# A change to a kernel

A Trainium2 kernel in raw Bass. Each change is traced through the code before it is run; then its result is given, and at the end why.

## The inputs

From the reference program:

~~~python
kernel_name = 'mk_macaron_d1_jaxref_r2_d80416'
_drawn_inputs = setup_inputs
def setup_inputs(seed: int=0):
    np.random.seed(seed)
    _w = jnp.asarray
    def _L0_attn_setup():
        import jax, jax.numpy as jnp
        import numpy as np
        BSZ, T, D, N, R = (2, 1024, 1024, 16, 128)
        key = jax.random.key(seed)
        ks = jax.random.split(key, 5)
        x = jax.random.normal(ks[0], (BSZ, T, D), dtype=jnp.float32)
        W_xproj = jax.random.normal(ks[1], (R + 2 * N, D), dtype=jnp.float32) * 0.02
        W_dt = jax.random.normal(ks[2], (D, R), dtype=jnp.float32) * 0.02
        b_dt = jnp.exp(jax.random.uniform(ks[3], (D,), minval=np.log(0.001), maxval=np.log(0.1)).astype(jnp.float32))
        A_log = jax.random.normal(ks[4], (D, N), dtype=jnp.float32) * 0.01
        D_param = jnp.ones((D,), dtype=jnp.float32)
        return {'x': x, 'W_xproj': W_xproj, 'W_dt': W_dt, 'b_dt': b_dt, 'A_log': A_log, 'D_param': D_param}
    _L0_attn_in = _L0_attn_setup()
    def _L0_ffn_setup():
        import jax, jax.numpy as jnp
        import numpy as np
        TOPK = 4
        key = jax.random.key(seed)
        k_x, k_a, k_b, k_w, k_bias = jax.random.split(key, 5)
        b, s, h, j, a, r = (4, 1024, 1024, 1024, 64, 16)
        x = jax.random.normal(k_x, (b, s, h), dtype=jnp.float32)
        A = jax.random.normal(k_a, (a, r, h), dtype=jnp.float32) * 0.02
        B = jax.random.normal(k_b, (a, j, r), dtype=jnp.float32) * 0.02
        W = jax.random.normal(k_w, (j, h), dtype=jnp.float32) * 0.02
        bias = jax.random.normal(k_bias, (j,), dtype=jnp.float32) * 0.02
        return {'x': x, 'A': A, 'B': B, 'W': W, 'bias': bias}
    _L0_ffn_in = _L0_ffn_setup()
    _d = {'L0_attn_x': _L0_attn_in['x'], 'L0_attn_W_xproj': _L0_attn_in['W_xproj'], 'L0_attn_W_dt': _L0_attn_in['W_dt'], 'L0_attn_b_dt': _L0_attn_in['b_dt'], 'L0_attn_A_log': _L0_attn_in['A_log'], 'L0_attn_D_param': _L0_attn_in['D_param'], 'L0_ffn_A': _L0_ffn_in['A'], 'L0_ffn_B': _L0_ffn_in['B'], 'L0_ffn_W': _L0_ffn_in['W'], 'L0_ffn_bias': _L0_ffn_in['bias']}
    _x0 = _d['L0_attn_x']
    _d['L0_attn_x'] = jax.random.normal(jax.random.fold_in(jax.random.key(seed), 1), (2, 2048, 1024), dtype=_x0.dtype)
    del _x0
    return _d
def setup_inputs(seed=0):
    import zlib
    import numpy as np
    out = dict(_drawn_inputs(seed))
    spreads = {'L0_attn_D_param': (1.0, 0.2)}
    factors = {'L0_attn_b_dt': 5.578, 'L0_attn_A_log': 8.0, 'L0_ffn_A': 3.11, 'L0_ffn_bias': 3.66}
    for name, (base, spread) in spreads.items():
        noise = np.random.default_rng([zlib.crc32(name.encode()), seed]).standard_normal(out[name].shape)
        drawn = base * np.exp(spread * noise) if base else spread * noise
        out[name] = jnp.asarray(drawn.astype(out[name].dtype))
    for name, factor in factors.items():
        out[name] = (out[name] * factor).astype(out[name].dtype)
    return out
~~~

## The kernel

This version passes the check below.

~~~python
import concourse.bass as bass
from concourse import mybir
from contextlib import ExitStack
P = 128
NG = 32
TOPK = 4
EPS = 1e-5
X_SCALE = 1024.0
V_SCALE = 2.0 ** -21
NH = 4
NPR = 3
NXT = 3
LEAD = 14
MIX_END = 48
SCAN0 = 5
SCAN1 = 58
class Unit:
    def __init__(self, u, kind, n):
        self.u, self.kind, self.p, self.h = u, kind, u % 2, u // 2
        self.w = n if kind == 1 else None
        self.v = n if kind == 2 else None
        self.slots = []
        self.zs = {}
        self.after = None
        self.f1s, self.f2s, self.z_end = 0, 0, 0
def plan(NF, NCH, KD):
    NSL = NCH * NG + 3
    slot_unit, first = {}, 0
    for u in range(SCAN0, SCAN1):
        last = (u + 1 - SCAN0) * (NCH * NG) // (SCAN1 - SCAN0)
        for n in range(first, last):
            slot_unit[n] = (u, n - first)
        first = last
    for n in range(3):
        slot_unit[NCH * NG + n] = (SCAN1, n)
    us, w, v = [], 0, 0
    for u in range(2 * NF):
        mixed = (u - LEAD + 1) * (NF - LEAD) // (MIX_END - LEAD) + LEAD
        ready = v < NF and slot_unit[(v // 4 + 1) * NG + 2][0] <= u - 2
        if w < NF and (u < LEAD or w < mixed or not ready):
            us.append(Unit(u, 1, w)); w += 1
        else:
            assert ready, u
            us.append(Unit(u, 2, v)); v += 1
    f1_at = [a.u for a in us if a.kind == 1]
    for n in range(NSL):
        us[slot_unit[n][0]].slots.append(n)
    NTL = NCH * KD
    prev = (0, 0)
    for t in range(NTL):
        s = 4 * t - 6
        u, i = slot_unit[s] if s >= 0 else (SCAN0 - 1, 3)
        at = (SCAN0 - 1, 2) if t == 0 else (u, 0) if i == 0 else (u, 1) if i < 3 else (u + 1, 0)
        assert at > prev, (t, at, prev)
        if t % KD == 0:
            f = f1_at[4 * (t // KD) + 3]
            assert at[0] >= f + 2 or (at[0] == f + 1 and at[1] == 2), (t, at, f)
        us[at[0]].zs[at[1]] = t
        prev = at
    f1s = f2s = zs = 0
    for a, b in zip(us, us[1:] + [None]):
        a.after = b
        f1s += a.kind == 1
        f2s += a.kind == 2
        zs += len(a.zs)
        a.f1s, a.f2s, a.z_end = f1s, f2s, zs
    return us
def build(nc, x, AT, BT, WT, bias, WxT, WdtT, b_dt, A_log, D_par, out):
    f32, f16, bf16, i32 = mybir.dt.float32, mybir.dt.float16, mybir.dt.bfloat16, mybir.dt.int32
    ALU, ACT, AX = mybir.AluOpType, mybir.ActivationFunctionType, mybir.AxisListType
    RMAX = bass.bass_isa.ReduceOp.max
    BSZ, T, D = x.shape
    KD = D // P
    R16 = 16
    NE = AT.shape[1] // R16
    NS = 16
    NN = 4
    NJ = P // NN
    RX = WdtT.shape[0]
    NX = WxT.shape[1]
    NTOK = BSZ * T
    NF = NTOK // P
    CT = 4 * P
    NCH = NTOK // CT
    CB = NCH // BSZ
    HF = D // 2
    KB = KD // 2
    NGRP = NCH * NG
    x_r = x.rearrange("b t d -> (b t) d")
    out_r = out.rearrange("b t d -> (b t) d")
    x2_d = nc.dram_tensor("x2_scratch", (NTOK, D), f32, kind="Internal").ap()
    xnT_d = nc.dram_tensor("xnT_scratch", (NTOK, D), f32, kind="Internal").ap()
    yT_d = nc.dram_tensor("yT_scratch", (NTOK, D), f32, kind="Internal").ap()
    dr_d = nc.dram_tensor("delta_rank_scratch", (NTOK, P), f32, kind="Internal").ap()
    bc_d = nc.dram_tensor("bc_scratch", (2 * NS, NTOK), f32, kind="Internal").ap()
    dd_d = nc.dram_tensor("delta_scratch", (NCH * D * 2, CT), f32, kind="Internal").ap()
    xnT_u = xnT_d.rearrange("(u p) (k t) -> p u k t", p=P, t=P)
    yT_u = yT_d.rearrange("(u p) (k t) -> p u k t", p=P, t=P)
    dr_u = dr_d.rearrange("(u p) t -> p u t", p=P)
    US = plan(NF, NCH, KD)
    ctx = ExitStack()
    with ctx:
        def sb(name, shape, dt=f32):
            return ctx.enter_context(nc.sbuf_tensor(name, shape, dt))
        def sem(name):
            return ctx.enter_context(nc.semaphore(name))
        wA = sb("wA", [P, 2, KD, D], f16)
        wB = sb("wB", [P, 2, KD, D], f16)
        wW = sb("wW", [P, 2, KD, D], f16)
        wx = sb("wx", [P, KD, NX])
        wdt = sb("wdt", [RX, D])
        mreg = sb("mreg", [P, (4 * NH + 4 * NPR + 8 + NXT + 3) * CT])
        o = 0
        Hr = mreg[:, o:o + 4 * NH * CT].rearrange("p (g s t) -> p g s t", g=NH, s=4); o += 4 * NH * CT
        Dr = mreg[:, o:o + 2 * NPR * CT].rearrange("p (s t) -> p s t", s=2 * NPR); o += 2 * NPR * CT
        Ur = mreg[:, o:o + 2 * NPR * CT].rearrange("p (s t) -> p s t", s=2 * NPR); o += 2 * NPR * CT
        Br = mreg[:, o:o + 4 * CT].rearrange("p (s t) -> p s t", s=4); o += 4 * CT
        Cr = mreg[:, o:o + 4 * CT].rearrange("p (s t) -> p s t", s=4); o += 4 * CT
        xt = mreg[:, o:o + NXT * CT].rearrange("p (s t) -> p s t", s=NXT); o += NXT * CT
        dd = mreg[:, o:o + 2 * CT].rearrange("p (s t) -> p s t", s=2); o += 2 * CT
        drT = mreg[:, o:o + CT]; o += CT
        stage = [mreg[:, n * KD * D:(n + 1) * KD * D].rearrange("p (k n) -> p k n", k=KD) for n in range(2)]
        xin = sb("xin", [P, 2, D])
        xn = sb("xn", [P, D])
        auxs = sb("auxs", [P, D])
        auxs3 = auxs[:, :].rearrange("p (k t) -> p k t", k=KD)
        xT = sb("xT", [P, 2, KD, P], f16)
        sel = sb("sel", [P, D])
        sel3 = sel[:, :].rearrange("p (a r) -> p a r", r=R16)
        un = sel[:, :].bitcast(f16).rearrange("p (c a r) -> p c a r", c=2, r=R16)
        un2 = sel[:, :].bitcast(f16).rearrange("p (c k q) -> p c k q", c=2, k=KD)
        uT = sb("uT", [P, 2, KD, P], f16)
        auxy = uT[:, :, :, :].rearrange("p c k t -> p (c k t)").bitcast(f32).rearrange("p (k t) -> p k t", k=KD)
        drs = auxs[:, 0:P]
        bcs = auxs[:, P:2 * P]
        brow = sb("brow", [P, D], bf16)
        onesb = sb("onesb", [P, P], bf16)
        idf = sb("idf", [P, P])
        idh = sb("idh", [P, P], f16)
        Em = sb("Em", [P, NJ])
        nA = sb("nA", [P, P])
        hst = sb("hst", [P, P])
        bdt = sb("bdt", [P, KD])
        Dp = sb("Dp", [P, KD])
        n2 = sb("n2", [P, NE + 4])
        n2m = sb("n2m", [P, NE + 4])
        top = sb("top", [P, 8])
        mask = sb("mask", [P, NE])
        vh0 = sb("vh0", [P, R16], f16)
        amx = sb("amx", [P, 4])
        amr = sb("amr", [P, 4])
        sc = sb("sc", [P, 16])
        cst = sb("cst", [P, 4])
        lnb = {n: {k: sb(f"{n}_{k}", [P, w]) for k, w in
                   (("st", 12), ("mv", 2), ("ve", 1), ("r0", 1), ("t", 1), ("r", 1), ("nm", 1))} for n in ("ln1", "ln2")}
        def pb(name, shape, dt=f32):
            return ctx.enter_context(nc.psum_tensor(name, shape, dt))
        pv = pb("pv", [P, 2, HF])
        po = pb("po", [P, 2, HF])
        pt = pb("pt", [P, HF])
        pA = pb("pA", [P, 2, CT])
        py = pb("py", [P, CT])
        pth = (pt[:, :].bitcast(f16), pv[:, 0, :].bitcast(f16))
        ptn = (pv[:, 0, :], pt[:, :])
        pj = pv[:, 0, :]
        pvs = pv[:, 0, 0:R16]
        pvl = pv[:, 0, R16:2 * R16]
        pz = pv[:, 1, :]
        s_wld = [sem(f"s_wld{n}") for n in range(3)]
        s_cst = sem("s_cst"); s_idz = sem("s_idz"); s_id = sem("s_id"); s_amx = sem("s_amx"); s_amr = sem("s_amr")
        s_scl = sem("s_scl"); s_whi = sem("s_whi"); s_wlo = sem("s_wlo"); s_bp = sem("s_bp"); s_bmv = sem("s_bmv")
        s_nA = sem("s_nA"); s_set = sem("s_set"); s_eps = sem("s_eps")
        s_ldx = [sem(f"s_ldx{n}") for n in range(2)]
        s_ldy = sem("s_ldy")
        s_stx = [sem(f"s_stx{n}") for n in range(2)]
        s_stn = sem("s_stn"); s_stp = sem("s_stp"); s_std = sem("s_std")
        s_mv = sem("s_mv"); s_xn = sem("s_xn")
        s_xT = sem("s_xT"); s_xhi = sem("s_xhi"); s_xlo = sem("s_xlo")
        s_vec = sem("s_vec"); s_sq = sem("s_sq"); s_n2 = sem("s_n2"); s_mk = sem("s_mk"); s_gm = sem("s_gm")
        s_u = sem("s_u"); s_uT = sem("s_uT"); s_uc = sem("s_uc")
        s_out = sem("s_out"); s_res = sem("s_res")
        s_mv2 = sem("s_mv2"); s_xn2 = sem("s_xn2")
        s_nT = sem("s_nT"); s_nc = sem("s_nc"); s_pj = sem("s_pj"); s_pc = sem("s_pc")
        s_yT = sem("s_yT"); s_ya = sem("s_ya")
        s_ldr = sem("s_ldr")
        s_ldb = [sem(f"s_ldb{n}") for n in range(4)]; s_ldc = [sem(f"s_ldc{n}") for n in range(4)]
        s_ldt = [sem(f"s_ldt{n}") for n in range(NXT)]; s_sty = [sem(f"s_sty{n}") for n in range(NXT)]
        s_ldd = [sem(f"s_ldd{n}") for n in range(NPR)]; s_ldu = [sem(f"s_ldu{n}") for n in range(NPR)]
        s_z = sem("s_z"); s_l = sem("s_l"); s_du = sem("s_du"); s_dc = sem("s_dc")
        s_dA = sem("s_dA"); s_sc = sem("s_sc"); s_sv = sem("s_sv"); s_bm = sem("s_bm"); s_cm = sem("s_cm")
        s_e = sem("s_e"); s_y = sem("s_y")
        block = ctx.enter_context(nc.Block())
        def column(i):
            return 16 * (i // 16 % KD) + i % 16
        def slot_of(a, n):
            return a.slots[n] if n < len(a.slots) else None
        def blocks_in(a):
            groups = [g for g in a.slots if g < NGRP]
            return (4 * groups[0], 4 * len(groups)) if groups else (0, 0)
        @block.sync
        def _(sp):
            sp.dma_start(stage[0], AT.rearrange("(k p) n -> p k n", p=P)).then_inc(s_wld[0], 16)
            sp.dma_start(stage[1], WT.rearrange("(k p) n -> p k n", p=P)).then_inc(s_wld[2], 16)
            sp.dma_start(bdt[:, :], b_dt).then_inc(s_cst, 16)
            sp.dma_start(Dp[:, :], D_par).then_inc(s_cst, 16)
            sp.dma_start(nA[:, :], A_log).then_inc(s_cst, 16)
            sp.dma_start(wx[:, :, :], WxT.rearrange("(k p) n -> p k n", p=P)).then_inc(s_cst, 16)
            sp.dma_start(wdt[:, :], WdtT).then_inc(s_cst, 16)
            sp.dma_start(uT[0:1, :, :, :].rearrange("p c k t -> p (c k t)").bitcast(f32), bias).then_inc(s_cst, 16)
            sp.dma_start(xin[:, 0, :], x_r[0:P, :]).then_inc(s_ldx[0], 16)
            sp.wait_ge(s_whi, 1)
            sp.wait_ge(s_wlo, 1)
            sp.dma_start(stage[0], BT.rearrange("(k p) n -> p k n", p=P)).then_inc(s_wld[1], 16)
            sp.wait_ge(s_bp, 1)
            for n in range(2):
                sp.dma_start(brow[n + 1:n + 2, :], auxs[0:1, n * HF:(n + 1) * HF].bitcast(bf16)).then_inc(s_bmv, 16)
            def pieces(a):
                return a.rearrange("p (u t) -> p u t", t=P)
            def load_y(b, a):
                if b.kind == 2:
                    row = b.v * P
                    sp.wait_ge(s_out, a.u * 2 + 2)
                    for n in range(NXT):
                        sp.wait_ge(s_sty[n], 16 * len(range(n, (b.v // 4 + 1) * KD, NXT)))
                    src = yT_d[row:row + P, :].rearrange("p (k t) -> p k t", t=P)
                    sp.dma_start(auxy, src).then_inc(s_ldy, 16)
            def load_x(b, a):
                sp.wait_ge(s_stx[b.p], b.h * 16)
                sp.wait_ge(s_xn2, a.f1s - (a.kind == 1))
                row = (b.w if b.kind == 1 else b.v) * P
                sp.dma_start(xin[:, b.p, :], (x_r if b.kind == 1 else x2_d)[row:row + P, :]).then_inc(s_ldx[b.p], 16)
            def pair_of(t, what, h):
                rows = dd_d[(2 * t + what) * P:(2 * t + what + 1) * P, :].rearrange("(j s) t -> j (s t)", s=4)
                return rows[:, 2 * h * CT:2 * (h + 1) * CT].unsqueeze(1).broadcast_to([NJ, NN, 2 * CT])
            def spread_delta(t, h):
                n = 2 * t + h
                sp.wait_ge(s_std, 32 * (t + 1))
                sp.wait_ge(s_dA, max(16 * (t - 1) - (2 if h else 0) + (16 if h else 0), 0) if n >= NPR else 0)
                dst = Dr[:, 2 * (n % NPR):2 * (n % NPR) + 2, :].rearrange("p s t -> p (s t)")
                sp.dma_start(dst, pair_of(t, 0, h)).then_inc(s_ldd[n % NPR], 16)
            def spread_inputs(t, h):
                n = 2 * t + h
                sp.wait_ge(s_std, 32 * (t + 1))
                sp.wait_ge(s_bm, (8 * (t - 1) if h == 0 else 8 * t - 1) if n >= NPR else 0)
                dst = Ur[:, 2 * (n % NPR):2 * (n % NPR) + 2, :].rearrange("p s t -> p (s t)")
                sp.dma_start(dst, pair_of(t, 1, h)).then_inc(s_ldu[n % NPR], 16)
            def spread_b(q, g):
                sp.wait_ge(s_stp, 32 * (4 * q + 4))
                sp.wait_ge(s_bm, 2 * max(NG * q - 4 + g + 1, 0) if q else 0)
                src = bc_d[NN * g:NN * (g + 1), q * CT:(q + 1) * CT].unsqueeze(0).broadcast_to([NJ, NN, CT])
                sp.dma_start(Br[:, g, :], src).then_inc(s_ldb[g], 16)
            def spread_c(q, g):
                sp.wait_ge(s_stp, 32 * (4 * q + 4))
                sp.wait_ge(s_cm, NG * q - 4 + g + 1 if q else 0)
                src = bc_d[NS + NN * g:NS + NN * (g + 1), q * CT:(q + 1) * CT].unsqueeze(0).broadcast_to([NJ, NN, CT])
                sp.dma_start(Cr[:, g, :], src).then_inc(s_ldc[g], 16)
            def load_ranks(q):
                sp.wait_ge(s_stp, 32 * (4 * q + 4))
                sp.wait_ge(s_z, KD * q)
                sp.dma_start(pieces(drT), dr_u[:, 4 * q:4 * q + 4, :]).then_inc(s_ldr, 16)
            def load_tile(t):
                q, k = t // KD, t % KD
                if k == 0:
                    load_ranks(q)
                sp.wait_ge(s_stn, 16 * (4 * q + 4))
                sp.wait_ge(s_sty[t % NXT], 16 * (t // NXT))
                sp.dma_start(pieces(xt[:, t % NXT, :]), xnT_u[:, 4 * q:4 * q + 4, k, :]).then_inc(s_ldt[t % NXT], 16)
            def store_tile(t):
                q, k = t // KD, t % KD
                sp.wait_ge(s_y, t + 1)
                sp.dma_start(yT_u[:, 4 * q:4 * q + 4, k, :], pieces(xt[:, t % NXT, :])).then_inc(s_sty[t % NXT], 16)
            def slot(a, n):
                G = slot_of(a, n)
                if G is None:
                    return
                t = G // 4 + 1
                if G % 4 == 2:
                    if t < NGRP // 4:
                        spread_inputs(t, 0)
                        spread_inputs(t, 1)
                        spread_delta(t, 0)
                    if t >= 2:
                        store_tile(t - 2)
                if G % 4 == 3 and t < NGRP // 4:
                    spread_delta(t, 1)
                if G % NG >= 28 and G // NG + 1 < NCH:
                    spread_b(G // NG + 1, G % NG - 28)
                if (G - 30) % NG < 4 and 30 <= G < NGRP - 2:
                    spread_c((G - 30) // NG + 1, (G - 30) % NG)
            def unit(l, a, b):
                late = l if l and l.kind == 1 else None
                slot(a, 0)
                if 0 in a.zs:
                    load_tile(a.zs[0])
                if b:
                    load_x(b, a)
                if late:
                    sp.wait_ge(s_nc, late.w * 2 + 2)
                    sp.dma_start(xnT_d[late.w * P:(late.w + 1) * P, :], auxs[:, :]).then_inc(s_stn, 16)
                slot(a, 1)
                slot(a, 2)
                if 1 in a.zs:
                    load_tile(a.zs[1])
                if late:
                    sp.wait_ge(s_pc, late.w + 1)
                    sp.dma_start(dr_d[late.w * P:(late.w + 1) * P, :], drs).then_inc(s_stp, 16)
                    sp.dma_start(bc_d[:, late.w * P:(late.w + 1) * P], bcs[P - 2 * NS:P, :]).then_inc(s_stp, 16)
                if a.u == SCAN0 - 1:
                    load_tile(a.zs[2])
                    for g in range(4):
                        spread_b(0, g)
                        spread_c(0, g)
                slot(a, 3)
                slot(a, 4)
                if b and b.after:
                    load_y(b.after, a)
                sp.wait_ge(s_res, a.u * 2 + 2)
                dst = (x2_d if a.kind == 1 else out_r)[(a.w if a.kind == 1 else a.v) * P:, :][0:P, :]
                sp.dma_start(dst, xin[:, a.p, :]).then_inc(s_stx[a.p], 16)
                if a.u == SCAN0 - 1:
                    for h in range(2):
                        spread_inputs(0, h)
                        spread_delta(0, h)
            for l, a in zip([None] + US, US):
                unit(l, a, a.after)
            for n in range(2):
                sp.wait_ge(s_stx[n], 16 * NF)
        @block.gpsimd
        def _(pool):
            pool.memset(idf[:, :], 0.0).then_inc(s_idz, 1)
            pool.memset(idh[:, :], 0.0).then_inc(s_idz, 1)
            pool.wait_ge(s_idz, 2)
            for m in (idf, idh):
                pool.affine_select(out=m[:, :], in_=m[:, :], compare_op=ALU.not_equal, fill=1.0, base=0,
                                   pattern=[[-1, P]], channel_multiplier=1).then_inc(s_id, 1)
            pool.memset(onesb[:, :], 1.0).then_inc(s_id, 1)
            for n in range(3):
                pool.wait_ge(s_amx, n + 1)
                pool.partition_all_reduce(amr[:, n:n + 1], amx[:, n:n + 1], P, RMAX).then_inc(s_amr, 1)
            def times_b(G):
                t, g = G // 4, G % 4
                pool.wait_ge(s_e, max(G - NH + 1, 0))
                pool.wait_ge(s_ldb[g], 16 * (G // NG + 1))
                b = Br[:, g, :].unsqueeze(1)
                pair = [(2 * t + h) % NPR for h in range(2)]
                if g in (1, 2) and pair[0] < pair[1]:
                    u = Ur[:, 2 * pair[0]:2 * pair[0] + 4, :]
                    pool.tensor_tensor(Hr[:, G % NH, :, :], u, b.broadcast_to([P, 4, CT]), ALU.mult).then_inc(s_bm, 2)
                    return
                for h in range(2):
                    pool.wait_ge(s_ldu[pair[h]], 16 * ((2 * t + h) // NPR + 1))
                    u = Ur[:, 2 * pair[h]:2 * pair[h] + 2, :]
                    pool.tensor_tensor(Hr[:, G % NH, 2 * h:2 * h + 2, :], u, b.broadcast_to([P, 2, CT]),
                                       ALU.mult).then_inc(s_bm, 1)
            def times_c(G):
                g = G % 4
                pool.wait_ge(s_sv, G + 1)
                pool.wait_ge(s_ldc[g], 16 * (G // NG + 1))
                h = Hr[:, G % NH, :, :]
                pool.tensor_tensor(h, h, Cr[:, g, :].unsqueeze(1).broadcast_to([P, 4, CT]), ALU.mult).then_inc(s_cm, 1)
            times_b(0)
            times_b(1)
            for G in range(NGRP):
                if G + 2 < NGRP:
                    times_b(G + 2)
                times_c(G)
        @block.tensor
        def _(pe):
            pe.wait_ge(s_id, 3)
            def blocks(dst, src, sem_done, idt):
                for k in range(KB):
                    last = nc.tensor.transpose(dst[:, k * P:(k + 1) * P], src(k), idt)
                last.then_inc(sem_done, 1)
            def product(dst, lhs, w, nb, third, first, stop):
                if third < 2:
                    for k in range(third * KB, (third + 1) * KB):
                        for wb in range(2):
                            last = nc.tensor.matmul(dst, lhs[:, 0, k, :], w[:, wb, k, nb * HF:(nb + 1) * HF],
                                                    start=(first and k == 0 and wb == 0), stop=False)
                else:
                    for k in range(KD):
                        last = nc.tensor.matmul(dst, lhs[:, 1, k, :], w[:, 0, k, nb * HF:(nb + 1) * HF],
                                                start=False, stop=(stop and k == KD - 1))
                return last
            def norm_blocks(b, half):
                if half == 0:
                    pe.wait_ge(s_xn, b.u + 1)
                pe.wait_ge(s_uc, max(b.u * 2 - half, 0))
                blocks(ptn[half], lambda k: xn[:, (half * KB + k) * P:(half * KB + k + 1) * P], s_xT, idf[:, :])
            def y_blocks(b, half):
                if half == 0:
                    pe.wait_ge(s_ldy, b.v * 16 + 16)
                else:
                    pe.wait_ge(s_ya, b.v * 2 + 1)
                blocks(pt, lambda k: auxy[:, half * KB + k, :], s_yT, idf[:, :])
            def experts(b, nb, third):
                if nb == 0 and third != 1:
                    pe.wait_ge(s_xhi, b.u * 2 + 2)
                    pe.wait_ge(s_xlo, b.u * 2 + (1 if third == 0 else 2))
                last = product(pv[:, nb, :], xT, wA, nb, third, True, True)
                if third == 2:
                    last.then_inc(s_vec, 1)
            def base(a, nb, third):
                if third == 0:
                    pe.wait_ge(s_res, max(a.u * 2 - 1 + nb, 0))
                    nc.tensor.matmul(po[:, nb, :], onesb[:, :], brow[:, nb * HF:(nb + 1) * HF], start=True, stop=False)
                product(po[:, nb, :], xT, wW, nb, third, False, False)
            def routed_blocks(a, part):
                pe.wait_ge(s_u, a.u * 2 + 1 + part)
                for k in range(KD):
                    last = nc.tensor.transpose(pth[part][:, k * P:(k + 1) * P], un2[:, part, k, :], idh[:, :])
                last.then_inc(s_uT, 1)
            def routed(a, nb, third):
                if nb == 0 and third != 1:
                    pe.wait_ge(s_uc, a.u * 2 + (1 if third == 0 else 2))
                last = product(po[:, nb, :], uT, wB, nb, third, False, True)
                if third == 2:
                    last.then_inc(s_out, 1)
            def scan_blocks(l, half):
                if half == 0:
                    pe.wait_ge(s_xn2, l.w + 1)
                else:
                    pe.wait_ge(s_nc, l.w * 2 + 1)
                blocks(pt, lambda k: xn[:, (half * KB + k) * P:(half * KB + k + 1) * P], s_nT, idf[:, :])
            def scan_products(a, l):
                pe.wait_ge(s_nc, l.w * 2 + 2)
                pe.wait_ge(s_u, a.u * 2 + 2)
                for n, col in enumerate((0, NX - P)):
                    for k in range(KD):
                        last = nc.tensor.matmul(pj[:, n * P:(n + 1) * P], wx[:, k, col:col + P], auxs3[:, k, :],
                                                start=(k == 0), stop=(k == KD - 1))
                last.then_inc(s_pj, 1)
            def z(a, pos):
                if pos not in a.zs:
                    return
                t = a.zs[pos]
                q, k = t // KD, t % KD
                if k == 0:
                    pe.wait_ge(s_ldr, 16 * (q + 1))
                pe.wait_ge(s_gm, a.u + 1)
                pe.wait_ge(s_dc, t)
                nc.tensor.matmul(pz, wdt[:, k * P:(k + 1) * P], drT, start=True, stop=True).then_inc(s_z, 1)
            def states(a, n):
                G = slot_of(a, n)
                if G is None or G < 2 or G - 2 >= NGRP:
                    return
                G -= 2
                g = G % 4
                pe.wait_ge(s_cm, G + 1)
                if g == 0:
                    pe.wait_ge(s_y, G // 4)
                for s in range(4):
                    last = nc.tensor.matmul(py[32 * s:32 * s + 32, :], Em[:, :], Hr[:, G % NH, s, :],
                                            start=(g == 0), stop=(g == 3), tile_position=(0, 32 * s))
                last.then_inc(s_e, 1)
            def unit(l, a, b):
                late = l if l and l.kind == 1 else None
                y = b if b and b.kind == 2 else None
                base(a, 0, 0)
                base(a, 0, 1)
                if late:
                    scan_blocks(late, 0)
                states(a, 0)
                base(a, 0, 2)
                if late:
                    scan_blocks(late, 1)
                z(a, 0)
                base(a, 1, 0)
                if y:
                    if late:
                        pe.wait_ge(s_nc, late.w * 2 + 2)
                    y_blocks(y, 0)
                base(a, 1, 1)
                if y:
                    y_blocks(y, 1)
                base(a, 1, 2)
                if late:
                    scan_products(a, late)
                states(a, 1)
                if late:
                    pe.wait_ge(s_nc, late.w * 2 + 2)
                if y:
                    pe.wait_ge(s_ya, y.v * 2 + 2)
                routed_blocks(a, 0)
                states(a, 2)
                if late:
                    pe.wait_ge(s_pc, late.w + 1)
                routed_blocks(a, 1)
                routed(a, 0, 0)
                routed(a, 0, 1)
                routed(a, 0, 2)
                z(a, 1)
                routed(a, 1, 0)
                if b:
                    norm_blocks(b, 0)
                routed(a, 1, 1)
                if b:
                    norm_blocks(b, 1)
                routed(a, 1, 2)
                states(a, 3)
                z(a, 2)
                if b:
                    experts(b, 0, 0)
                if b:
                    experts(b, 0, 1)
                if b:
                    experts(b, 0, 2)
                if b:
                    pe.wait_ge(s_dc, a.z_end)
                    experts(b, 1, 0)
                if b:
                    experts(b, 1, 1)
                if b:
                    experts(b, 1, 2)
                states(a, 4)
            pe.wait_ge(s_cst, 16 * 6)
            pe.wait_ge(s_wlo, 3)
            pe.wait_ge(s_whi, 3)
            pe.wait_ge(s_bmv, 32)
            pe.wait_ge(s_set, 1)
            norm_blocks(US[0], 0)
            norm_blocks(US[0], 1)
            for nb in range(2):
                for third in range(3):
                    experts(US[0], nb, third)
            for l, a in zip([None] + US, US):
                unit(l, a, a.after)
        @block.scalar
        def _(act):
            act.preload_act_table_set("natural_log_exp_and_others")
            for n, (w, st, col) in enumerate(((wA, 0, 0), (wB, 0, 1), (wW, 1, 2))):
                act.wait_ge(s_scl, 1 if n == 0 else 2)
                for k in range(KD):
                    last = nc.scalar.activation(w[:, 0, k, :], stage[st][:, k, :], ACT.Identity, scale=sc[:, col:col + 1])
                last.then_inc(s_whi, 1)
            act.wait_ge(s_cst, 16 * 6)
            nc.scalar.activation(nA[:, :], nA[:, :], ACT.Exp).then_inc(s_nA, 1)
            def refine(ln, scale_col):
                t = lnb[ln]
                nc.scalar.activation(t["r0"][:, :], t["mv"][:, 1:2], ACT.Ln, bias=cst[:, 0:1])
                nc.scalar.activation(t["ve"][:, :], t["mv"][:, 1:2], ACT.Identity, bias=cst[:, 0:1])
                nc.scalar.activation(t["nm"][:, :], t["mv"][:, 0:1], ACT.Identity, scale=-1.0)
                act.drain()
                nc.scalar.activation(t["r0"][:, :], t["r0"][:, :], ACT.Exp, scale=-0.5)
                act.drain()
                nc.scalar.activation(t["t"][:, :], t["ve"][:, :], ACT.Identity, scale=t["r0"][:, :])
                act.drain()
                nc.scalar.activation(t["t"][:, :], t["t"][:, :], ACT.Identity, scale=t["r0"][:, :])
                act.drain()
                scale = X_SCALE if scale_col == 1 else 1.0
                nc.scalar.activation(t["t"][:, :], t["t"][:, :], ACT.Identity, scale=-0.5 * scale,
                                     bias=cst[:, scale_col:scale_col + 1])
                act.drain()
                nc.scalar.activation(t["r"][:, :], t["t"][:, :], ACT.Identity, scale=t["r0"][:, :])
                act.drain()
                nc.scalar.activation(t["nm"][:, :], t["nm"][:, :], ACT.Identity, scale=t["r"][:, :])
                act.drain()
            def prepare(b):
                act.wait_ge(s_mv, b.u + 1)
                refine("ln1", 1)
            def normed(b, nT):
                act.wait_ge(s_nT, nT)
                nc.scalar.activation(xn[:, :], xin[:, b.p, :], ACT.Identity, scale=lnb["ln1"]["r"][:, :],
                                     bias=lnb["ln1"]["nm"][:, :]).then_inc(s_xn, 1)
            def high(b, half):
                act.wait_ge(s_xT, b.u * 2 + 1 + half)
                nc.scalar.activation(xT[:, 0, half * KB:(half + 1) * KB, :].rearrange("p k t -> p (k t)"), ptn[half],
                                     ACT.Copy).then_inc(s_xhi, 1)
            def squares(b, nb):
                act.wait_ge(s_vec, b.u * 2 + 1 + nb)
                if nb == 0:
                    act.wait_ge(s_uT, b.u * 2)
                nc.scalar.activation(sel[:, nb * HF:(nb + 1) * HF], pv[:, nb, :], ACT.Square).then_inc(s_sq, 1)
            def chosen(a):
                act.wait_ge(s_n2, a.u + 1)
                nc.scalar.activation(mask[:, :], n2m[:, 0:NE], ACT.Relu, scale=-1.0).then_inc(s_mk, 1)
            def routed_copy(a, part, y_done):
                act.wait_ge(s_uT, a.u * 2 + 1 + part)
                if part == 0:
                    act.wait_ge(s_yT, 2 * y_done)
                nc.scalar.activation(uT[:, part, :, :].rearrange("p k t -> p (k t)"), pth[part], ACT.Copy).then_inc(s_uc, 1)
            def normed2(a, xT_done):
                act.wait_ge(s_mv2, a.w + 1)
                refine("ln2", 2)
                act.wait_ge(s_xT, xT_done)
                nc.scalar.activation(xn[:, :], xin[:, a.p, :], ACT.Identity, scale=lnb["ln2"]["r"][:, :],
                                     bias=lnb["ln2"]["nm"][:, :]).then_inc(s_xn2, 1)
            def scan_input_copies(l, half):
                act.wait_ge(s_nT, l.w * 2 + 1 + half)
                if half == 0:
                    act.wait_ge(s_stp, l.w * 32)
                nc.scalar.activation(auxs[:, half * HF:(half + 1) * HF], pt[:, :], ACT.Copy).then_inc(s_nc, 1)
            def projection_copies(l):
                act.wait_ge(s_pj, l.w + 1)
                act.wait_ge(s_stn, l.w * 16 + 16)
                nc.scalar.activation(drs, pj[:, 0:P], ACT.Copy)
                nc.scalar.activation(bcs[P - 2 * NS:P, :], pj[P - 2 * NS:P, P:2 * P], ACT.Copy)
                act.drain().then_inc(s_pc, 1)
            def magnitudes(a, pos):
                if pos not in a.zs:
                    return
                t = a.zs[pos]
                k = t % KD
                act.wait_ge(s_z, t + 1)
                act.wait_ge(s_std, 32 * t)
                nc.scalar.activation(dd[:, 0, :], pz, ACT.Abs, bias=bdt[:, k:k + 1])
                nc.scalar.activation(dd[:, 1, :], pz, ACT.Relu, bias=bdt[:, k:k + 1])
            def softplus(a, pos):
                if pos not in a.zs:
                    return
                t = a.zs[pos]
                act.drain()
                nc.scalar.activation(dd[:, 0, :], dd[:, 0, :], ACT.Exp, scale=-1.0)
                act.drain()
                nc.scalar.activation(pz, dd[:, 0, :], ACT.Ln, bias=1.0).then_inc(s_l, 1)
            def delta_copy(a, pos):
                if pos in a.zs:
                    act.wait_ge(s_du, a.zs[pos] + 1)
                    nc.scalar.activation(dd[:, 0, :], pz, ACT.Copy).then_inc(s_dc, 1)
            def delta_out(a, pos):
                if pos not in a.zs:
                    return
                t = a.zs[pos]
                act.wait_ge(s_dc, t + 1)
                for n in range(2):
                    dst = dd_d[(2 * t + n) * P:(2 * t + n + 1) * P, :].rearrange("(i s) c -> s i c", s=4)
                    act.dma_start(dst, dd[:, n, :]).then_inc(s_std, 16)
            def decay(i):
                if i >= 4 * NGRP:
                    return
                n = i // 16 * 2 + i % 4 // 2
                act.wait_ge(s_ldd[n % NPR], 16 * (n // NPR + 1))
                act.wait_ge(s_sc, max(i - 1, 0))
                c = column(i)
                nc.scalar.activation(pA[:, i % 2, :], Dr[:, 2 * (n % NPR) + i % 2, :], ACT.Exp, scale=nA[:, c:c + 1]).then_inc(s_dA, 1)
            def unit(l, a, b):
                late = l if l and l.kind == 1 else None
                first, count = blocks_in(a)
                def decays(lo, hi):
                    for i in range(lo, hi):
                        if count and i < count + 2:
                            decay(first + i)
                if a.u == SCAN0:
                    act.wait_ge(s_set, 1)
                    decay(0)
                    decay(1)
                squares(a, 1)
                chosen(a)
                if late:
                    scan_input_copies(late, 0)
                decays(2, 4)
                if late:
                    scan_input_copies(late, 1)
                decays(4, 5)
                magnitudes(a, 0)
                decays(5, 7)
                softplus(a, 0)
                decays(7, 9)
                if late:
                    projection_copies(late)
                decays(9, 10)
                delta_copy(a, 0)
                routed_copy(a, 0, a.f2s + (b is not None and b.kind == 2))
                decays(10, 11)
                delta_out(a, 0)
                routed_copy(a, 1, 0)
                decays(11, 12)
                if b:
                    prepare(b)
                if b:
                    normed(b, 2 * (a.f1s - (a.kind == 1)))
                decays(12, 14)
                magnitudes(a, 1)
                decays(14, 15)
                if b:
                    high(b, 0)
                softplus(a, 1)
                decays(15, 16)
                if b:
                    high(b, 1)
                decays(16, 18)
                delta_copy(a, 1)
                delta_out(a, 1)
                decays(18, 19)
                magnitudes(a, 2)
                softplus(a, 2)
                delta_copy(a, 2)
                delta_out(a, 2)
                if a.kind == 1:
                    normed2(a, a.u * 2 + 4)
                decays(19, 20)
                if b:
                    squares(b, 0)
                decays(20, 22)
            act.wait_ge(s_eps, 1)
            prepare(US[0])
            normed(US[0], 0)
            high(US[0], 0)
            high(US[0], 1)
            squares(US[0], 0)
            for l, a in zip([None] + US, US):
                unit(l, a, a.after)
        @block.vector
        def _(dve):
            V = nc.vector
            V.memset(sc[:, :], 0.0)
            V.memset(brow[:, :], 0.0)
            V.memset(n2[:, NE:NE + 4], -1.0)
            V.memset(cst[:, 3:4], 0.0)
            V.memset(cst[:, 0:1], EPS)
            V.memset(cst[:, 1:2], 1.5 * X_SCALE)
            V.memset(cst[:, 2:3], 1.5).then_inc(s_eps, 1)
            order = ((0, 0, 0), (1, 0, 1), (2, 1, 2))
            dve.drain()
            def largest(n, st, ld):
                dve.wait_ge(s_wld[ld], 16)
                V.tensor_reduce(amx[:, n:n + 1], stage[st].rearrange("p k n -> p (k n)"), AX.X, ALU.max,
                                apply_absolute_value=True).then_inc(s_amx, 1)
            def power(n):
                dve.wait_ge(s_amr, n + 1)
                V.tensor_scalar(sc[:, 8:9].bitcast(i32), amr[:, n:n + 1].bitcast(i32), 0x7F800000, None, ALU.bitwise_and)
                dve.drain()
                V.tensor_scalar(sc[:, 8:9], sc[:, 8:9], 2.0 ** -40, 2.0 ** 40, ALU.max, ALU.min)
                dve.drain()
                V.reciprocal(sc[:, 9:10], sc[:, 8:9])
                dve.drain()
                V.tensor_scalar(sc[:, 4 + n:5 + n], sc[:, 9:10], 2.0 ** 13, None, ALU.mult)
                dve.drain()
            def low(w, st, col, n):
                dve.wait_ge(s_whi, n + 1)
                for k in range(KD):
                    last = V.scalar_tensor_tensor(w[:, 1, k, :], stage[st][:, k, :], sc[:, col:col + 1], w[:, 0, k, :],
                                                  ALU.mult, ALU.subtract)
                last.then_inc(s_wlo, 1)
            largest(*order[0])
            power(0)
            V.tensor_copy(sc[:, 0:1], sc[:, 4:5]).then_inc(s_scl, 1)
            low(wA, 0, 0, 0)
            largest(*order[1])
            largest(*order[2])
            power(1)
            power(2)
            V.tensor_tensor(sc[:, 10:11], sc[:, 4:5], sc[:, 5:6], ALU.mult)
            dve.drain()
            V.tensor_scalar(sc[:, 10:11], sc[:, 10:11], 2.0 ** -7, None, ALU.mult)
            V.tensor_scalar(sc[:, 11:12], sc[:, 6:7], X_SCALE, None, ALU.mult)
            dve.drain()
            V.tensor_tensor(sc[:, 12:13], sc[:, 10:11], sc[:, 11:12], ALU.min)
            V.reciprocal(sc[:, 13:14], sc[:, 4:5])
            dve.drain()
            V.tensor_scalar(sc[:, 1:2], sc[:, 12:13], sc[:, 13:14], 2.0 ** 7, ALU.mult, ALU.mult)
            V.reciprocal(sc[:, 14:15], sc[:, 12:13])
            V.tensor_scalar(sc[:, 2:3], sc[:, 12:13], 1.0 / X_SCALE, None, ALU.mult).then_inc(s_scl, 1)
            dve.drain()
            V.tensor_scalar(sc[:, 3:4], sc[:, 14:15], 0.5, None, ALU.mult)
            dve.wait_ge(s_cst, 16 * 6)
            brw = uT[0:1, :, :, :].rearrange("p c k t -> p (c k t)").bitcast(f32)
            b2, b3 = (auxs[0:1, n * HF:(n + 1) * HF].bitcast(bf16) for n in range(2))
            V.tensor_scalar(xn[0:1, :], brw, sc[0:1, 12:13], None, ALU.mult)
            dve.drain()
            V.tensor_copy(brow[0:1, :], xn[0:1, :])
            dve.drain()
            V.tensor_tensor(xn[0:1, :], xn[0:1, :], brow[0:1, :], ALU.subtract)
            dve.drain()
            V.tensor_copy(b2, xn[0:1, :])
            dve.drain()
            V.tensor_tensor(xn[0:1, :], xn[0:1, :], b2, ALU.subtract)
            dve.drain()
            V.tensor_copy(b3, xn[0:1, :]).then_inc(s_bp, 1)
            low(wB, 0, 1, 1)
            low(wW, 1, 2, 2)
            dve.wait_ge(s_id, 2)
            V.tensor_reduce(Em[:, :], idf[:, :].rearrange("p (j n) -> p j n", n=NN), AX.X, ALU.add)
            dve.wait_ge(s_nA, 1)
            V.tensor_scalar(nA[:, :], nA[:, :], -1.0, None, ALU.mult)
            dve.drain().then_inc(s_set, 1)
            def stats(ln, src, s_done):
                t = lnb[ln]
                for n in range(2):
                    V.bn_stats(t["st"][:, 6 * n:6 * n + 6], src[:, n * HF:(n + 1) * HF])
                dve.drain()
                V.bn_aggr(t["mv"][:, :], t["st"][:, :]).then_inc(s_done, 1)
            def add_y(b, half):
                if half == 0:
                    dve.wait_ge(s_ldx[b.p], b.h * 16 + 16)
                dve.wait_ge(s_yT, b.v * 2 + 1 + half)
                dst = xin[:, b.p, half * HF:(half + 1) * HF]
                V.tensor_tensor(dst, pt[:, :], dst, ALU.add).then_inc(s_ya, 1)
            def unit_stats(b):
                if b.kind == 1:
                    dve.wait_ge(s_ldx[b.p], b.h * 16 + 16)
                else:
                    dve.drain()
                dve.wait_ge(s_xn, b.u)
                stats("ln1", xin[:, b.p, :], s_mv)
            def low_part(b, half):
                dve.wait_ge(s_xhi, b.u * 2 + 1 + half)
                hi = xT[:, 0, half * KB:(half + 1) * KB, :].rearrange("p k t -> p (k t)")
                lo = xT[:, 1, half * KB:(half + 1) * KB, :].rearrange("p k t -> p (k t)")
                V.tensor_tensor(lo, ptn[half], hi, ALU.subtract).then_inc(s_xlo, 1)
            def sums(a, nb):
                dve.wait_ge(s_sq, a.u * 2 + 1 + nb)
                V.tensor_reduce(n2[:, nb * NE // 2:(nb + 1) * NE // 2], sel3[:, nb * NE // 2:(nb + 1) * NE // 2, :],
                                AX.X, ALU.add)
            def choose(a):
                sums(a, 1)
                dve.drain()
                V.max(top[:, :], n2[:, 0:NE])
                dve.drain()
                V.memset(top[:, TOPK:8], -1.0)
                dve.drain()
                dve.wait_ge(s_mk, a.u)
                V.match_replace(out=n2m[:, :], in_to_replace=top[:, :], in_values=n2[:, :], imm_value=-1.0).then_inc(s_n2, 1)
            def gather(a):
                mask_b = mask[:, :].unsqueeze(2).broadcast_to([P, NE, R16])
                dve.wait_ge(s_mk, a.u + 1)
                V.tensor_tensor(sel3, pv[:, :, :].rearrange("p b (a r) -> p (b a) r", r=R16), mask_b,
                                ALU.mult).then_inc(s_gm, 1)
                dve.drain()
                V.tensor_reduce(pvs, sel[:, :].rearrange("p (a r) -> p r a", r=R16), AX.X, ALU.add)
                dve.drain()
                V.tensor_scalar(vh0[:, :], pvs, V_SCALE, None, ALU.mult)
                V.scalar_tensor_tensor(un[:, 0, :, :], mask_b, V_SCALE, pvs.unsqueeze(1).broadcast_to([P, NE, R16]),
                                       ALU.mult, ALU.mult).then_inc(s_u, 1)
                dve.drain()
                V.scalar_tensor_tensor(pvl, pvs, V_SCALE, vh0[:, :], ALU.mult, ALU.subtract)
                dve.drain()
                V.tensor_tensor(un[:, 1, :, :], mask_b, pvl.unsqueeze(1).broadcast_to([P, NE, R16]), ALU.mult).then_inc(s_u, 1)
            def result(a, nb):
                dve.wait_ge(s_out, a.u * 2 + 1 + nb)
                dst = xin[:, a.p, nb * HF:(nb + 1) * HF]
                V.scalar_tensor_tensor(dst, po[:, nb, :], sc[:, 3:4], dst, ALU.mult, ALU.add).then_inc(s_res, 1)
            def delta(a, pos):
                if pos not in a.zs:
                    return
                t = a.zs[pos]
                dve.wait_ge(s_l, t + 1)
                V.tensor_tensor(pz, pz, dd[:, 1, :], ALU.add)
                dve.drain()
                dve.wait_ge(s_ldt[t % NXT], 16 * (t // NXT + 1))
                V.tensor_tensor(dd[:, 1, :], pz, xt[:, t % NXT, :], ALU.mult).then_inc(s_du, 1)
            def scan(i):
                G, s, c = i // 4, i % 4, column(i)
                if s == 0:
                    dve.wait_ge(s_bm, 2 * G + 2)
                    dve.wait_ge(s_sv, max(G - NG + 1, 0))
                h = Hr[:, G % NH, s, :]
                before = hst[:, c:c + 1] if G // NG % CB else cst[:, 3:4]
                dve.wait_ge(s_dA, i + 1)
                V.tensor_tensor_scan(h, pA[:, i % 2, :], h, before, ALU.mult, ALU.add).then_inc(s_sc, 1)
                if s == 3:
                    dve.drain()
                    V.tensor_reduce(hst[:, c - 3:c + 1], Hr[:, G % NH, :, CT - 1:CT], AX.X, ALU.add).then_inc(s_sv, 1)
            def sum_up(a, n):
                S = slot_of(a, n)
                if S is None or S < 6 or (S - 6) % 4:
                    return
                t = (S - 6) // 4
                dve.wait_ge(s_e, 4 * t + 4)
                V.scalar_tensor_tensor(xt[:, t % NXT, :], xt[:, t % NXT, :], Dp[:, t % KD:t % KD + 1], py[:, :],
                                       ALU.mult, ALU.add).then_inc(s_y, 1)
            def unit(l, a, b):
                first, count = blocks_in(a)
                def scans(lo, hi):
                    for i in range(lo, hi):
                        if i % 4 == 0:
                            sum_up(a, i // 4)
                        if i < count:
                            scan(first + i)
                choose(a)
                scans(0, 2)
                gather(a)
                scans(2, 4)
                if b and b.kind == 2:
                    add_y(b, 0)
                scans(4, 6)
                if b and b.kind == 2:
                    add_y(b, 1)
                scans(6, 8)
                delta(a, 0)
                scans(8, 9)
                if b:
                    unit_stats(b)
                scans(9, 12)
                result(a, 0)
                scans(12, 14)
                if b:
                    low_part(b, 0)
                scans(14, 17)
                delta(a, 1)
                if b:
                    low_part(b, 1)
                result(a, 1)
                delta(a, 2)
                if a.kind == 1:
                    dve.drain()
                    dve.wait_ge(s_xn2, a.w)
                    stats("ln2", xin[:, a.p, :], s_mv2)
                scans(17, 20)
                if b:
                    sums(b, 0)
            unit_stats(US[0])
            low_part(US[0], 0)
            low_part(US[0], 1)
            sums(US[0], 0)
            for l, a in zip([None] + US, US):
                unit(l, a, a.after)
def kernel(L0_attn_x, L0_attn_W_xproj, L0_attn_W_dt, L0_attn_b_dt, L0_attn_A_log, L0_attn_D_param,
           L0_ffn_A, L0_ffn_B, L0_ffn_W, L0_ffn_bias):
    import numpy as np
    import concourse.bacc as bacc
    from concourse.bass_utils import run_bass_kernel_spmd
    c = np.ascontiguousarray
    x = np.asarray(L0_attn_x)
    D = x.shape[2]
    A, B, W = np.asarray(L0_ffn_A), np.asarray(L0_ffn_B), np.asarray(L0_ffn_W)
    blocks = D // P
    arrays = {
        "x": c(x),
        "AT": c(A.reshape(-1, D).T),
        "BT": c(B.transpose(0, 2, 1).reshape(-1, B.shape[1])),
        "WT": c(W.T),
        "bias": c(np.asarray(L0_ffn_bias).reshape(1, -1)),
        "WxT": c(np.asarray(L0_attn_W_xproj).T),
        "WdtT": c(np.asarray(L0_attn_W_dt).T),
        "b_dt": c(np.asarray(L0_attn_b_dt).reshape(blocks, P).T),
        "A_log": c(np.asarray(L0_attn_A_log).reshape(blocks, 4, 32, 4, 4).transpose(2, 4, 0, 3, 1).reshape(P, -1)),
        "D_par": c(np.asarray(L0_attn_D_param).reshape(blocks, P).T),
    }
    nc = bacc.Bacc("TRN2", target_bir_lowering=False, num_devices=1, dynamic_dma_scratch_size=1024)
    args = [nc.dram_tensor(n, a.shape, mybir.dt.from_np(a.dtype), kind="ExternalInput").ap() for n, a in arrays.items()]
    out = nc.dram_tensor("out", x.shape, mybir.dt.float32, kind="ExternalOutput").ap()
    build(nc, *args, out)
    r = run_bass_kernel_spmd(nc, [arrays], core_ids=[0])
    return r.results[0]["out"]
~~~

## The check

Each version is built for the chip and then run in the instruction-level simulator with its race detector on. The run must end, and the outputs must be finite and agree with the reference within bounds. A version can fail by a data race, a semaphore race, a deadlock, NaN or inf, wrong values, a read of memory that it has not written, or a refusal by the build. The simulator fills memory that was never written with NaN and refuses most reads of bytes that still belong to an earlier tile. The race detector takes semaphore waits and drains, with what follows from them, as order. Queue order serves between TensorE's matmuls and transposes, except in the row-tile case below; on another engine it does not order a compute instruction's write after an earlier compute instruction's read, whatever the distance. It also counts as data races, when nothing orders them, two engines on one PSUM bank and 32-partition quadrant, reads included; two matmuls from different row tiles of one tiling mode into one bank and quadrant; and two Pool instructions in which different Q7 cores both read or both write the same 16 partitions, the cores being counted from each operand's start partition. A wait on an engine's compute instruction covers its earlier compute instructions. Most reads of SBUF or PSUM bytes last written under another tensor's name are refused, padding included.

## Change 1, to the kernel above

~~~diff
--- before.py
+++ after.py
@@ -177,7 +177,7 @@
         s_mv = sem("s_mv"); s_xn = sem("s_xn")
         s_xT = sem("s_xT"); s_xhi = sem("s_xhi"); s_xlo = sem("s_xlo")
         s_vec = sem("s_vec"); s_sq = sem("s_sq"); s_n2 = sem("s_n2"); s_mk = sem("s_mk"); s_gm = sem("s_gm")
-        s_u = sem("s_u"); s_uT = sem("s_uT"); s_uc = sem("s_uc")
+        s_u = sem("s_u"); s_uc = [sem(f"s_uc{n}") for n in range(2)]
         s_out = sem("s_out"); s_res = sem("s_res")
         s_mv2 = sem("s_mv2"); s_xn2 = sem("s_xn2")
         s_nT = sem("s_nT"); s_nc = sem("s_nc"); s_pj = sem("s_pj"); s_pc = sem("s_pc")
@@ -385,7 +385,6 @@
             def norm_blocks(b, half):
                 if half == 0:
                     pe.wait_ge(s_xn, b.u + 1)
-                pe.wait_ge(s_uc, max(b.u * 2 - half, 0))
                 blocks(ptn[half], lambda k: xn[:, (half * KB + k) * P:(half * KB + k + 1) * P], s_xT, idf[:, :])
             def y_blocks(b, half):
                 if half == 0:
@@ -405,14 +404,9 @@
                     pe.wait_ge(s_res, max(a.u * 2 - 1 + nb, 0))
                     nc.tensor.matmul(po[:, nb, :], onesb[:, :], brow[:, nb * HF:(nb + 1) * HF], start=True, stop=False)
                 product(po[:, nb, :], xT, wW, nb, third, False, False)
-            def routed_blocks(a, part):
-                pe.wait_ge(s_u, a.u * 2 + 1 + part)
-                for k in range(KD):
-                    last = nc.tensor.transpose(pth[part][:, k * P:(k + 1) * P], un2[:, part, k, :], idh[:, :])
-                last.then_inc(s_uT, 1)
             def routed(a, nb, third):
                 if nb == 0 and third != 1:
-                    pe.wait_ge(s_uc, a.u * 2 + (1 if third == 0 else 2))
+                    pe.wait_ge(s_uc[third // 2], 16 * a.u + 16)
                 last = product(po[:, nb, :], uT, wB, nb, third, False, True)
                 if third == 2:
                     last.then_inc(s_out, 1)
@@ -481,11 +475,9 @@
                     pe.wait_ge(s_nc, late.w * 2 + 2)
                 if y:
                     pe.wait_ge(s_ya, y.v * 2 + 2)
-                routed_blocks(a, 0)
                 states(a, 2)
                 if late:
                     pe.wait_ge(s_pc, late.w + 1)
-                routed_blocks(a, 1)
                 routed(a, 0, 0)
                 routed(a, 0, 1)
                 routed(a, 0, 2)
@@ -569,16 +561,17 @@
             def squares(b, nb):
                 act.wait_ge(s_vec, b.u * 2 + 1 + nb)
                 if nb == 0:
-                    act.wait_ge(s_uT, b.u * 2)
+                    act.wait_ge(s_uc[0], 16 * b.u)
+                    act.wait_ge(s_uc[1], 16 * b.u)
                 nc.scalar.activation(sel[:, nb * HF:(nb + 1) * HF], pv[:, nb, :], ACT.Square).then_inc(s_sq, 1)
             def chosen(a):
                 act.wait_ge(s_n2, a.u + 1)
                 nc.scalar.activation(mask[:, :], n2m[:, 0:NE], ACT.Relu, scale=-1.0).then_inc(s_mk, 1)
             def routed_copy(a, part, y_done):
-                act.wait_ge(s_uT, a.u * 2 + 1 + part)
+                act.wait_ge(s_u, a.u * 2 + 1 + part)
                 if part == 0:
                     act.wait_ge(s_yT, 2 * y_done)
-                nc.scalar.activation(uT[:, part, :, :].rearrange("p k t -> p (k t)"), pth[part], ACT.Copy).then_inc(s_uc, 1)
+                act.dma_start_transpose(uT[:, part, :, :], un2[:, part, :, :].rearrange("p k q -> p (k q)")).then_inc(s_uc[part], 16)
             def normed2(a, xT_done):
                 act.wait_ge(s_mv2, a.w + 1)
                 refine("ln2", 2)
~~~

### Trace

1. The diff, hunk by hunk.
 - Semaphores: `s_uT` and the scalar `s_uc` go; `s_uc[0]` and `s_uc[1]` arrive. The total is unchanged.
 - `norm_blocks` loses its wait on `s_uc`. It writes pv bank 0 (half 0) and pt (half 1).
 - `routed_blocks` is deleted, with its waits on `s_u` at 2u+1 and 2u+2 and its writes to `pth[0]` (pt) and `pth[1]` (pv bank 0).
 - `routed` waits for `s_uc[third // 2]` at 16u+16.
 - The PE `unit` loses both calls.
 - `squares` with nb 0 waits for both `s_uc` at 16·b.u.
 - `routed_copy` waits on `s_u` and issues `act.dma_start_transpose` from `un2` (bytes of sel) into `uT[:, part]`, adding 16.

2. Leftover names. `s_uT` stood in the declaration, `routed_blocks`, `squares` and `routed_copy`; all four changed. `s_uc` remains only in `routed`, `squares` and `routed_copy`, indexed each time. `pth` is still defined but unused.

3. Shape and mapping. The source is `[128, 1024]` f16, column k·128+q. The destination is `[128, 8, 128]`. The old code gave uT[q, part, k, t] = un2[t, part, k, q]. Transposing [128, 1024] gives 1024 rows, folded as k blocks of 128 partitions, which is the same if the call folds its rows into the middle dimension. The printed lines do not show the call's body. Both sides hold 131072 elements, and the order (partition, block, column) is the natural one.

4. Legality. The Trainium skill's DMA transpose section asks for an HWDGE issuer, an SBUF destination, a 2-byte dtype, a partition count that is a multiple of 16 and 32-byte alignment. ACT issues, uT is SBUF, the dtype is f16, there are 128 partitions, and part 1 starts 2048 bytes in. The tensors allocated before sel and uT have per-partition sizes such as 86016, 5120 and 4096, all multiples of 32. No other stream transposes: SP issues plain copies only and Pool issues no DMA. Two transposes from ACT form one stream, so the corruption hazard between streams does not arise.

5. Is `un2` complete when read? The first `s_u` increment sits on the write of `un[:, 0]`, the second on `un[:, 1]`. Unit 0: ACT waits for 1, then 2. Unit 31: 63, then 64. The part 0 DMA reads sel bytes 0..2047 while DVE writes bytes 2048..4095 for part 1; the ranges are disjoint. Reads of sel by the `pvs` reduce come before the drain and before both writes.

6. Who overwrites sel while a DMA reads it? Next is `squares(b, 0)`, after `s_uc[0]` and `s_uc[1]` reach 16·b.u. For b.u = 1 this is 16, exactly the first transpose of each part. `squares(b, 1)` follows on ACT, and DVE's `gather(b)` follows `s_mk`, which ACT raises after those waits. This closes.

7. Can the DMA overwrite uT while PE still reads it for the previous unit? The old `s_uT` wait covered `routed(a-1)`, since the transposes came later on PE. Now `s_u` stands directly before the issue, with the `s_yT` wait added for part 0. Earlier in ACT's unit, `squares(a, 1)` waits for `s_vec` at 2u+2, which PE raises in `experts(a, 1, 2)`. That is queued after `routed(a-1, 1, 2)`, and a wait on an engine's compute instruction covers its earlier compute instructions. Unit 0's bias bytes in uT were read by DVE long before its first `s_u`.

8. The alias `auxy` covers all 4096 bytes of uT. `load_y` waits for `s_out` at 2u+2, after PE's waits on both transposes. In the other direction, `act.wait_ge(s_yT, 2 * y_done)` stands before part 0, and part 1 follows it in ACT's stream. `y_done` counts b when b is of kind 2, whose `y_blocks` sit in the same PE unit. Both halves have been read by then.

9. `routed`: thirds 0 and 1 read `lhs[:, 0]` and third 2 reads `lhs[:, 1]`; `third // 2` gives 0 and 1. Unit 0 waits for 16, a middle unit 16 for 272, unit 31 for 512. Bank nb 1 comes later in the same stream. The skill's DMA page says only the full count of 16 means all data landed, and that when two DMAs in flight share a semaphore, a wait for the first one's count can pass before its data has fully landed. Transpose a+1 of one part is issued after ACT's wait at 16(a+1), so only one is in flight per semaphore. PE's wait for unit a precedes it too, through `s_vec`. No semaphore race follows.

10. pv bank 0 without the wait in `norm_blocks`. Its users in unit a include ACT squares, DVE `gather` with `pvs` and `pvl`, and `pj` with `projection_copies`. PE reaches `norm_blocks(b, 0)` after `routed(a, 0, 2)`, which waited for `s_uc[1]`; that DMA was issued after `s_u` at 2u+2, which stands on the last `pvl` read. The squares come before, through `s_sq` and DVE. The projection copies are covered by the surviving `s_pc` wait.

11. A weaker point: a DMA's completion does not show that ACT's earlier activations finished, whereas the old ACT increment did. Which ACT accesses could PE have relied on it for? `scan_input_copies` reads pt, and PE waits for `s_nc` at 2w+2 directly. `projection_copies` has `s_pc`. `pz` readers are followed by `s_dc`, awaited in `z` and before `experts(b, 1, 0)`. `chosen` touches no PE operand. Nothing is left uncovered.

12. pt without the wait: if neither late nor y exists, its last readers are `high(a, 1)` and `low_part(a, 1)`, and `experts(a, 0, 2)` waited for `s_xhi` and `s_xlo` at 2u+2. With y, `s_ya` at 2v+2 is awaited.

13. ACT's other uses of the lost `s_uT` coverage: `high(b)` overwrites xT after `s_xT`, which PE raises past `base(a)`. `normed(b)` has `s_nT`, and `high(a, 1)` covered the earlier transposes. auxs is held by `s_stp`, `s_pj` and `s_stn`. `scan_products` keeps its own wait for `s_u`.

14. Progress. `gather` needs only `s_mk`, raised before ACT waits for `s_u`; nothing inside it needs a later ACT instruction. `y_blocks` precede PE's wait on `s_uc`, and `add_y(b, 0)` follows scans 2 and 3, whose decays ACT queued earlier. No cycle forms.

15. Weighing. No race, deadlock or wrong index was found. The riskiest access is the transpose into uT while PE may still read the previous unit's; the `s_vec` wait in `squares(a, 1)` closes it. The remaining doubt is whether the builder accepts a 3-D destination with an SBUF source. A pass is forecast.

Verdict before the run: it passes the check (chance of passing: 77 in 100).

### Result

The version passed the check.

## Why change 1 passed

A near version failed with a semaphore race:

~~~text
SemaphoreRace: PE (I-4196) waits for semaphore $136 s_uc >= 16, which can be met by Activation (I-17470) (incremented it to 16) and also by Activation (I-17472) (incremented it to 32): on hardware the wait may pass after either.
~~~

From that version to this one:

~~~diff
--- before.py
+++ after.py
@@ -178,5 +178,5 @@
         s_xT = sem("s_xT"); s_xhi = sem("s_xhi"); s_xlo = sem("s_xlo")
         s_vec = sem("s_vec"); s_sq = sem("s_sq"); s_n2 = sem("s_n2"); s_mk = sem("s_mk"); s_gm = sem("s_gm")
-        s_u = sem("s_u"); s_uT = sem("s_uT"); s_uc = sem("s_uc")
+        s_u = sem("s_u"); s_uc = [sem(f"s_uc{n}") for n in range(2)]
         s_out = sem("s_out"); s_res = sem("s_res")
         s_mv2 = sem("s_mv2"); s_xn2 = sem("s_xn2")
@@ -407,5 +407,5 @@
             def routed(a, nb, third):
                 if nb == 0 and third != 1:
-                    pe.wait_ge(s_uc, 16 * (a.u * 2 + (1 if third == 0 else 2)))
+                    pe.wait_ge(s_uc[third // 2], 16 * a.u + 16)
                 last = product(po[:, nb, :], uT, wB, nb, third, False, True)
                 if third == 2:
@@ -477,4 +477,6 @@
                     pe.wait_ge(s_ya, y.v * 2 + 2)
                 states(a, 2)
+                if late:
+                    pe.wait_ge(s_pc, late.w + 1)
                 routed(a, 0, 0)
                 routed(a, 0, 1)
@@ -560,5 +562,6 @@
                 act.wait_ge(s_vec, b.u * 2 + 1 + nb)
                 if nb == 0:
-                    act.wait_ge(s_uc, 32 * b.u)
+                    act.wait_ge(s_uc[0], 16 * b.u)
+                    act.wait_ge(s_uc[1], 16 * b.u)
                 nc.scalar.activation(sel[:, nb * HF:(nb + 1) * HF], pv[:, nb, :], ACT.Square).then_inc(s_sq, 1)
             def chosen(a):
@@ -569,5 +572,5 @@
                 if part == 0:
                     act.wait_ge(s_yT, 2 * y_done)
-                act.dma_start_transpose(uT[:, part, :, :], un2[:, part, :, :].rearrange("p k q -> p (k q)")).then_inc(s_uc, 16)
+                act.dma_start_transpose(uT[:, part, :, :], un2[:, part, :, :].rearrange("p k q -> p (k q)")).then_inc(s_uc[part], 16)
             def normed2(a, xT_done):
                 act.wait_ge(s_mv2, a.w + 1)
~~~

The riskiest point is how completion of the two transposes is counted. ACT issues part 1 once `act.wait_ge(s_u, a.u * 2 + 1 + part)` and the issue of part 0 are past; nothing makes it wait for part 0's data. Both DMAs can therefore be in flight together.

The near version gave both `s_uc`, and PE waited for 16 before reading `lhs[:, 0]`. The message names two increments that can meet that wait: I-17470 (to 16) and I-17472 (to 32), likely unit 0's part 0 and part 1. The Trainium skill's DMA page gives the rule: each DMA's 16 is a count of independent completions, so two in flight need separate semaphores where a wait counts only the first.

Here `.then_inc(s_uc[part], 16)` and `pe.wait_ge(s_uc[third // 2], 16 * a.u + 16)` separate them: unit 0 waits for 16 on each, and unit 63 for 1024. The next transpose on the same semaphore is issued only after `act.wait_ge(s_uc[0], 16 * b.u)` and its `s_uc[1]` twin.

Overwriting uT is safe as well: `squares(a, 1)` waits for `s_vec` at 2u+2, which PE raises after `routed(a-1, 1, 2)`, and `act.wait_ge(s_yT, 2 * y_done)` protects `auxy`. The pass was in the simulator; on a chip, not run.

The trace in hindsight. The forecast was right. Step 9 decided it: separate semaphores, one transpose in flight on each, and the page's rule about sharing, which is what the near version broke. Steps 7 and 8 closed the overwrite of uT, and steps 10 to 12 closed the removed `norm_blocks` wait. Step 3 rested on the unprinted body of `dma_start_transpose` for the fold into (partition, block, column), and step 15 left open whether the builder takes a 3-D destination. The pass settles both for the builder and simulator.

To carry over. When an engine's copies are replaced by DMAs that share a completion semaphore, check whether the second can be issued before the first has landed. If it can, a wait for the first one's count needs a semaphore of its own.
